# Windowed attention, layer norms and iteratively normalised mixing of residual streams

A Trainium2 kernel in raw Bass, and a series of changes to it. Each change is traced through the code, then its result is given.

`run_pairs` walks each engine through steps -2 to 18 of a software pipeline over 16 pairs of batch rows, with four groups per step, and `s.at(k)` names the neighbouring pairs a step also serves. The tensor engine writes projections to `a_ps` and `b_ps`, scores to `s_ps`, and outputs and logits to `o_ps`. The vector and scalar engines work on the softmax and the layer norms and do the copying out of PSUM, and the sync engine issues the loads, the stores to `xn_dram` and the copies into `v_bd`. Many buffers exist in twos by pair or group parity, and explicit semaphores, most of which count pairs or groups, order the hand-overs. After the pairs, `xr_all` is loaded from `xn_dram`, row and column normalisations run in three streams, and `run_mix` combines and stores the rows.

## The inputs

The reference program's inputs, by name, type and shape:

~~~text
x: float32 [32, 64, 512]
ctx_4096: float32 [32, 64, 512]
g_xattn: float32 [1]
g_ffn: float32 [1]
L0_xattn_Wq: float32 [64, 64]
L0_xattn_bq: float32 [64]
L0_xattn_Wk: float32 [64, 64]
L0_xattn_bk: float32 [64]
L0_xattn_Wv: float32 [64, 64]
L0_xattn_bv: float32 [64]
L0_xattn_Wo: float32 [64, 64]
L0_xattn_bo: float32 [64]
L0_ffn_W_res: float32 [16, 512]
L0_ffn_W_pre: float32 [4, 512]
L0_ffn_W_post: float32 [4, 512]
L0_ffn_H_res_base: float32 [4, 4]
L0_ffn_H_pre_base: float32 [4]
L0_ffn_H_post_base: float32 [4]
L0_ffn_gate: float32 [1]
L0_ffn_W_branch: float32 [128, 128]
~~~

## The kernel

This version passes the check below. Parts that the changes do not touch are left out, as marked.

~~~python
from contextlib import ExitStack
import numpy as np
import concourse.bass as bass
from concourse import mybir
F32 = mybir.dt.float32
BF16 = mybir.dt.bfloat16
ALU = mybir.AluOpType
ACT = mybir.ActivationFunctionType
AX = mybir.AxisListType
P = 128
B, C, T = 32, 64, 512
HEADS, WINDOW = 8, 16
HD = C // HEADS
SCALE = float(HD) ** -0.5
PAD = WINDOW // 2
U, V = 4, 4
TB = 32
NTB = T // TB
KW = 48
NBLK = NTB + 1
TP = NBLK * TB
VW = TB + 1
PAIRS = B // 2
GT = 4
NG = NTB // GT
GROUPS = PAIRS * NG
NS, DIM = 4, 128
NTOK = B * C
TILES = NTOK * NS // P
QT = P // TB
NLOG = NS * NS + 2 * NS
NG1 = NS + 1
ITERS = 50
TAU = 0.1
LN_EPS = 1e-5
RMS_EPS = 1.1920929e-07
NEG = -1e30
LIFT = 2.0 ** 100
LN_LIFT = 100 * float(np.log(2.0))
C_BQ, C_BK, C_BV, C_BO, C_GX, C_GF, C_GATE, C_BASE = 0, 1, 2, 3, 4, 5, 6, 7
NSMALL = C_BASE + NLOG
K_ID, K_MASK, K_TOK, K_HEAD = 0, P, P + KW, 2 * P + KW
NCONST = K_HEAD + V
NPICK = NS * P + 2 * (NS - 1)
HALVES = 2 * (ITERS - 1)
STREAMS = 3
UNROLL = 7
assert (ITERS - 1) % UNROLL == 0
class Step:
    def __init__(self, i, c, per=2):
        self.i, self.c, self.per, self.fixed = i, c, per, isinstance(i, int)
    def at(self, off):
        return Step(self.i, self.c + off, self.per)
    def exists(self):
        return not self.fixed or 0 <= self.p < PAIRS
    @property
    def p(self):
        return self.i * self.per + self.c
    @property
    def b(self):
        return self.c % 2
    @property
    def uses(self):
        return self.i * (self.per // 2) + (self.c // 2 + 1)
class Group:
    def __init__(self, step, g):
        self.step, self.g = step.at(g // NG), g % NG
    def at(self, off):
        return Group(self.step, self.g + off)
    def exists(self):
        return self.step.exists()
    @property
    def n(self):
        return self.step.i * (2 * NG) + (self.step.c * NG + self.g)
    @property
    def b(self):
        return self.g % 2
def build(nc, x, ctxin, small, consts, pick_rows, w4, wl, wb, out, xn_dram):
    with ExitStack() as ctx:
        def sb(name, shape, dt=F32):
            return ctx.enter_context(nc.sbuf_tensor(name, shape, dt))
        def pb(name, shape):
            return ctx.enter_context(nc.psum_tensor(name, shape, F32))
        def sem(name):
            return ctx.enter_context(nc.semaphore(name))
        def sem2(name):
            return [sem(f"{name}{b}") for b in range(2)]
# ... lines 88 to 118 left out
        x2 = [sb(f"x2_{b}", [P, T]) for b in range(2)]
        stats2 = sb("stats2", [P, 6])
        mv2 = [sb(f"mv2_{b}", [P, 2]) for b in range(2)]
        ln2 = [sb(f"ln2_{b}", [P, 4]) for b in range(2)]
        xn2 = [sb(f"xn2_{b}", [P, T]) for b in range(2)]
        mv_all = sb("mv_all", [P, PAIRS, 2])
        xr_all = sb("xr_all", [P, PAIRS, QT * DIM])
        xr_t = [sb(f"xr_t{b}", [P, QT * P]) for b in range(2)]
        z_all = sb("z_all", [P, PAIRS, QT * DIM])
        logit = sb("logit", [P, PAIRS, NLOG])
        s_ps = [pb(f"s_ps{b}", [P, 2, 512]) for b in range(2)]
        o_ps = pb("o_ps", [P, GT, 256])
        l_ps = o_ps[:, 0, U * VW:U * VW + NLOG]
        a_ps = pb("a_ps", [P, 512])
        b_ps = pb("b_ps", [P, 512])
        NZERO = 13
        small_ld, w_ld, const_ld, wf_ld = (sem(s) for s in ("small_ld", "w_ld", "const_ld", "wf_ld"))
        zeroed, cleared, const_rdy, gain_rdy, settled = (
            sem(s) for s in ("zeroed", "cleared", "const_rdy", "gain_rdy", "settled"))
        act_g, vec_g = sem("act_g"), sem("vec_g")
        x_ld, c_ld, r_ld = sem2("x_ld"), sem2("c_ld"), sem2("r_ld")
        vx, xn_st = sem2("vx"), sem2("xn_st")
        st1_raw, st1, ln1_a, y1, nw1, xn_rdy = (sem(s) for s in ("st1_raw", "st1", "ln1_a", "y1", "nw1", "xn_rdy"))
        q_mm, k_mm, v_mm, q_ev, k_ev, v_ev, vt = (sem(s) for s in ("q_mm", "k_mm", "v_mm", "q_ev", "k_ev", "v_ev", "vt"))
        sc, mx, sub, ex, tr, pv, dn, rd, ov, nrm = (
            sem(s) for s in ("sc", "mx", "sub", "ex", "tr", "pv", "dn", "rd", "ov", "nrm"))
        oc, wo, xres, x2_rdy = sem("oc"), sem("wo"), sem("xres"), sem("x2_rdy")
        st2_raw, st2, mvc, ln2_a, y2, nw2, xn2_rdy = (
            sem(s) for s in ("st2_raw", "st2", "mvc", "ln2_a", "y2", "nw2", "xn2_rdy"))
        xt_mm, xt_ev, l_mm, l_ev, z_mm, z_ev = (sem(s) for s in ("xt_mm", "xt_ev", "l_mm", "l_ev", "z_mm", "z_ev"))
        def settle(eng):
            eng.sem_inc(settled, 1)
        def run_pairs(eng, program, after_first=lambda: None):
            program(Step(-1, 0))
            after_first()
            program(Step(-1, 1))
            for i in (0, 1):
                for c in range(2):
                    program(Step(i, c))
            with eng.Fori(2, PAIRS // 2 - 1) as i:
                for c in range(2):
                    program(Step(i, c))
            for i in (PAIRS // 2 - 1, PAIRS // 2):
                for c in range(2):
                    program(Step(i, c))
            program(Step(PAIRS // 2 + 1, 0))
        def row(t, s):
            return t[:, bass.ds(s.p, 1), :].rearrange("p a n -> p (a n)")
        x_pair = x.rearrange("(q b) c t -> q (b c) t", b=2)
        ctx_pair = ctxin.rearrange("(q b) c t -> q (b c) t", b=2)
        xn_pair = xn_dram.rearrange("(q r) n -> q r n", r=P)
        xn_tile = xn_dram.rearrange("(q t r) (j n) -> q (r j) t n", t=QT, r=TB, j=NS)
        def pick(ap, s):
            return ap[bass.ds(s.p, 1)].rearrange("a r n -> (a r) n")
        def pick_tile(ap, s):
            return ap[bass.ds(s.p, 1)].rearrange("a r t n -> (a r) t n")
        hbd = [sb(f"hbd{b}", [P, QT, TB, NS]) for b in range(2)]
# ... lines 176 to 197 left out
        def over_j(t, g):
            return t[:, g].unsqueeze(3).broadcast_to([P, g.stop - g.start, NS, NS])
        def over_i(t, g):
            return t[:, g].unsqueeze(2).broadcast_to([P, g.stop - g.start, NS, NS])
        def cols(t, g):
            return t[:, g].rearrange("p a i j -> p a j i")
        def flat(t):
            return t[:].rearrange("p a b -> p (a b)") if len(t.shape) == 3 else t[:].rearrange("p a b c -> p (a b c)")
# ... lines 206 to 210 left out
        def run_mix(eng, program, per=2):
            for c in range(per):
                program(Step(0, c, per))
            with eng.Fori(1, PAIRS // per) as i:
                for c in range(per):
                    program(Step(i, c, per))
        def of_pair(t, s, cols):
            return t[:, :, bass.ds(s.p, 1), cols].rearrange("p t a k -> p t (a k)")
        def own_token(t, s):
            return of_pair(t, s, slice(0, NS)).unsqueeze(2).broadcast_to([P, QT, TB, NS])
        def tiles(t):
            return t.rearrange("p (t n) -> p t n", t=QT)
        def refine_and_apply(eng, s, mv, ln, step, src, dst, done):
            var, y, t = mv[:, 1:2], ln[:, 1:2], ln[:, 2:3]
            settle(eng)
            eng.tensor_scalar(t, var, LN_EPS, y, ALU.add, ALU.mult).then_inc(step, 1)
            eng.wait_ge(step, s.p * 3 + 1)
            settle(eng)
            eng.tensor_scalar(ln[:, 3:4], t, y, -0.5, ALU.mult, ALU.mult).then_inc(step, 1)
            eng.wait_ge(step, s.p * 3 + 2)
            settle(eng)
            eng.tensor_scalar(t, ln[:, 3:4], 1.5, y, ALU.add, ALU.mult).then_inc(step, 1)
            eng.wait_ge(step, s.p * 3 + 3)
            settle(eng)
            eng.tensor_scalar(dst, src, mv[:, 0:1], t, ALU.subtract, ALU.mult).then_inc(done, 1)
        def normalise_input(eng, s2):
            eng.wait_ge(y1, s2.p + 1)
            if s2.at(-2).exists():
                eng.wait_ge(q_mm, s2.p - 1)
            refine_and_apply(eng, s2, mv1[s2.b], ln1[s2.b], nw1, x_in[s2.b][:], xn[s2.b][:], xn_rdy)
        with nc.Block() as block:
            @block.sync
            def _(sp):
                def load_x(s):
                    sp.dma_start(x_in[s.b][:], pick(x_pair, s)).then_inc(x_ld[s.b], 16)
                def load_ctx(s):
                    sp.dma_start(ctx_in[s.b][:], pick(ctx_pair, s)).then_inc(c_ld[s.b], 16)
                load_x(Step(0, 0))
                sp.dma_start(small_sb[:], small).then_inc(small_ld, 16)
                sp.dma_start(w4_sb[:], w4).then_inc(w_ld, 16)
                load_ctx(Step(0, 0))
                sp.dma_start(consts_sb[:], consts).then_inc(const_ld, 16)
                load_x(Step(0, 1))
                load_ctx(Step(0, 1))
                sp.dma_start(wl_sb[:], wl).then_inc(wf_ld, 16)
                sp.dma_start(wb_sb[:], wb).then_inc(wf_ld, 16)
                sp.dma_start(pick_sb[:], pick_rows).then_inc(pick_ld, 16)
                def pair(s):
                    s2, s1, m1, m2 = s.at(2), s.at(1), s.at(-1), s.at(-2)
                    if s2.exists() and s.exists():
                        sp.wait_ge(xn_rdy, s.p + 1)
                        load_x(s2)
                        sp.wait_ge(v_mm, s.p + 1)
                        settle(sp)
                        load_ctx(s2)
                    if s.exists():
                        if m2.exists():
                            sp.wait_ge(x2_rdy, m2.p + 1)
                            settle(sp)
                        sp.dma_start(x_res[s.b][:], pick(x_pair, s)).then_inc(r_ld[s.b], 16)
                    if m2.exists():
                        sp.wait_ge(xn2_rdy, m2.p + 1)
                        sp.dma_start(pick(xn_pair, m2), xn2[m2.b][:]).then_inc(xn_st[m2.b], 16)
                    if s1.exists():
                        sp.wait_ge(vt, s1.p + 1)
                        settle(sp)
                        last = Group(s1.at(-2), NG - 1)
                        if s1.fixed and s1.p == 0:
                            sp.wait_ge(cleared, 3)
                        if last.exists():
                            sp.wait_ge(pv, last.n + 1)
                        for u in range(U):
                            r = slice(TB * u, TB * u + TB)
                            sp.dma_start(v_bd[s1.b][r, u, :, :], v_t[s1.b][r, :, :]).then_inc(vx[s1.b], 16)
                run_pairs(sp, pair)
                for stored in xn_st:
                    sp.wait_ge(stored, 16 * PAIRS // 2)
                for k in range(4):
                    q = slice(k * PAIRS // 4, (k + 1) * PAIRS // 4)
                    sp.dma_start(xr_all[:, q].rearrange("p q (t n) -> p q t n", t=QT),
                                 xn_tile[q].rearrange("q p t n -> p q t n")).then_inc(xr_all_ld, 16)
                def store(s):
                    sp.wait_ge(out_rdy, s.p + 1)
                    settle(sp)
                    sp.dma_start(pick_tile(out_rows, s), tiles(row(z_all, s))).then_inc(out_st, 16)
                run_mix(sp, store)
                sp.wait_ge(out_st, 16 * PAIRS)
            @block.tensor
            def _(pe):
                pe.wait_ge(w_ld, 16)
                def scores(n):
                    s = n.step
                    if n.g == 0 and s.fixed and s.p == 0:
                        pe.wait_ge(const_rdy, 2)
                        pe.wait_ge(zeroed, NZERO)
                        pe.wait_ge(const_ld, 16)
                    if n.g == 0:
                        pe.wait_ge(q_ev, s.p + 1)
                        pe.wait_ge(k_ev, s.p + 1)
                    if n.at(-2).exists():
                        pe.wait_ge(sub, n.n - 1)
                    for h in range(2):
                        bank = s_ps[n.b][:, h, 0:2 * V * KW]
                        pe.matmul(bank, ident_bf[:], mask_bf[:].unsqueeze(1).broadcast_to([P, 2 * V, KW]),
                                  start=True, stop=False, skip_group_check=True)
                        for e in range(2):
                            tb = n.g * GT + 2 * h + e
                            t0 = tb * TB
                            mm = pe.matmul(s_ps[n.b][:, h, e * V * KW:(e + 1) * V * KW],
                                           q_bd[s.b][:, tb].rearrange("p u t -> p (u t)"),
                                           k_bd[s.b][:, :, t0:t0 + KW], start=False, stop=(e == 1), skip_group_check=True)
                    mm.then_inc(sc, 1)
                def values(n):
                    s = n.step
                    if n.g == 0:
                        pe.wait_ge(vx[s.b], s.uses * 16 * U)
                    pe.wait_ge(tr, n.n + 1)
                    if n.at(-1).exists():
                        pe.wait_ge(ov, n.n)
                    for e in range(GT):
                        for k in range(2):
                            mm = pe.matmul(o_ps[:, e, 0:U * VW], prob_t[n.b][:, k, e, :],
                                           v_bd[s.b][:, :, n.g * GT + e + k, :], start=(k == 0), stop=(k == 1))
                    mm.then_inc(pv, 1)
                def rows_transposed(m, s1):
                    pe.wait_ge(xn2_rdy, m.p + 1)
                    if s1.exists():
                        pe.wait_ge(v_ev, s1.p + 1)
                    else:
                        pe.wait_ge(z_ev, m.p)
                    for j in range(NS):
                        mm = pe.transpose(a_ps[:, j * P:(j + 1) * P], xn2[m.b][:, j * P:(j + 1) * P], ident)
                    mm.then_inc(xt_mm, 1)
                def logits(m):
                    if m.fixed and m.p == 0:
                        pe.wait_ge(wf_ld, 32)
                    pe.wait_ge(xt_ev, m.p + 1)
                    before = Group(m, 3 * NG - 2)
                    pe.wait_ge(ov, before.n + 1 if before.exists() else GROUPS)
                    for j in range(NS):
                        mm = pe.matmul(l_ps, xr_t[m.b][:, j:QT * P:NS], wl_sb[:, j, :],
                                       start=(j == 0), stop=(j == NS - 1))
                    mm.then_inc(l_mm, 1)
                def branch(m, s1):
                    if s1.exists():
                        pe.wait_ge(q_ev, s1.p + 1)
                    for t in range(QT):
                        mm = pe.matmul(a_ps[:, t * DIM:(t + 1) * DIM], xr_t[m.b][:, t * P:(t + 1) * P], wb_sb[:],
                                       start=True, stop=True)
                    mm.then_inc(z_mm, 1)
                def pair(s):
                    s1, m1, m2, m3 = s.at(1), s.at(-1), s.at(-2), s.at(-3)
                    for g in range(NG):
                        n = Group(s, g)
                        if n.exists():
                            scores(n)
                        if g == 1 and m3.exists():
                            logits(m3)
                        if n.at(-2).exists():
                            values(n.at(-2))
                        if g == 3 and m2.exists():
                            rows_transposed(m2, s1)
                        if g == 3 and m1.exists():
                            pe.wait_ge(oc, m1.p + 1)
                            if s1.exists():
                                pe.wait_ge(k_ev, s1.p + 1)
                            pe.matmul(b_ps[:], w4_sb[:, 3, :], o_c[m1.b][:], start=True, stop=True).then_inc(wo, 1)
                        if g == 0 and s1.exists():
                            pe.wait_ge(xn_rdy, s1.p + 1)
                            if m3.exists():
                                pe.wait_ge(xt_ev, m3.p + 1)
                            elif s.exists():
                                pe.wait_ge(v_ev, s.p + 1)
                            pe.matmul(a_ps[:], w4_sb[:, 0, :], xn[s1.b][:], start=True, stop=True).then_inc(q_mm, 1)
                        if g == 1 and s1.exists():
                            pe.wait_ge(c_ld[s1.b], s1.uses * 16)
                            if m2.exists():
                                pe.wait_ge(x2_rdy, m2.p + 1)
                            elif s.exists():
                                pe.wait_ge(k_ev, s.p + 1)
                            pe.matmul(b_ps[:], w4_sb[:, 1, :], ctx_in[s1.b][:], start=True, stop=True).then_inc(k_mm, 1)
                        if g == 1 and m3.exists():
                            branch(m3, s1)
                        if g == 2 and s1.exists():
                            if m3.exists():
                                pe.wait_ge(z_ev, m3.p + 1)
                            else:
                                pe.wait_ge(q_ev, s1.p + 1)
                            pe.matmul(a_ps[:], w4_sb[:, 2, :], ctx_in[s1.b][:], start=True, stop=True).then_inc(v_mm, 1)
                run_pairs(pe, pair)
                pe.wait_ge(sub, GROUPS)
                pe.wait_ge(z_ev, PAIRS)
                pe.wait_ge(l_ev, PAIRS)
                def to_rows(src, n, dst, done):
                    for t in range(QT):
                        for j in range(NS):
                            c0 = t * P + NS - 1 - j
                            mm = pe.matmul(dst[:, t * PAIRS * n:(t + 1) * PAIRS * n].rearrange("p (a k) -> p a k", k=n),
                                           pick_sb[:, c0:c0 + P], src[:, :, j, :], start=(j == 0), stop=(j == NS - 1))
                    mm.then_inc(done, 1)
                def branch_mixed(s):
                    pe.wait_ge(g_rdy, s.p + 1)
                    if s.at(-2).exists():
                        pe.wait_ge(gz_ev, s.p - 1)
                    for t in range(QT):
                        mm = pe.matmul(m_ps[s.b][:, t * DIM:(t + 1) * DIM], gbd[s.b][:, t].rearrange("p a i -> p (a i)"),
                                       row(z_all, s)[:, t * DIM:(t + 1) * DIM], start=True, stop=True)
                    mm.then_inc(gz_mm, 1)
                def rows_mixed(s):
                    pe.wait_ge(h_rdy[s.b], s.uses)
                    if s.at(-4).exists():
                        pe.wait_ge(out_rdy, s.p - 3)
                    for t in range(QT):
                        mm = pe.matmul(m_ps[s.c % 4][:, t * DIM:(t + 1) * DIM],
                                       h_bd[s.c % 4][:, t].rearrange("p a i -> p (a i)"),
                                       row(xr_all, s)[:, t * DIM:(t + 1) * DIM], start=True, stop=True)
                    mm.then_inc(hx_mm, 1)
                pe.wait_ge(pick_ld, 16)
                pe.wait_ge(vec_b, VB["g"])
# ... lines 430 to 437 left out
            def _(v):
# ... lines 439 to 446 left out
                for t in prob:
                    v.memset(t[:, :, KW:2 * TB], 0.0).then_inc(zeroed, 1)
                def clear():
                    v.wait_ge(const_ld, 16)
                    v.tensor_copy(ident_bf[:], ident).then_inc(const_rdy, 1)
                    v.tensor_copy(mask_bf[:], consts_sb[:, K_MASK:K_MASK + KW]).then_inc(const_rdy, 1)
                    v.wait_ge(act_g, 3)
                    v.tensor_scalar(gains[:, 6:7], gains[:, 2:3], 1.0, None, ALU.add).then_inc(vec_g, 1)
                    v.wait_ge(vec_g, 1)
                    v.reciprocal(gains[:, 7:8], gains[:, 6:7]).then_inc(vec_g, 1)
# ... lines 457 to 469 left out
                def pair(s):
                    s2, s1, m1, m2, m3 = s.at(2), s.at(1), s.at(-1), s.at(-2), s.at(-3)
                    for g in range(NG):
                        n = Group(s, g)
                        if g == 3 and s2.fixed and s2.p == 0:
                            normalise_input(v, s2)
                        if g == 2 and s.fixed and s.p == PAIRS + 1:
                            deviations()
                        if g == 3 and m1.exists():
                            v.wait_ge(nrm, m1.p * NG + NG)
                            if m1.at(-2).exists():
                                v.wait_ge(wo, m1.p - 1)
                            v.transpose(o_c[m1.b][:], o_t[m1.b][:].rearrange("p a d -> p (a d)")).then_inc(oc, 1)
                        if n.exists():
                            scores = s_ps[n.b][:, :, 0:2 * V * KW].rearrange("p h (a k) -> p h a k", k=KW)
                            v.wait_ge(sc, n.n + 1)
                            v.tensor_reduce(negmax[n.b][:].rearrange("p (h a) -> p h a", h=2), scores,
                                            AX.X, ALU.max, negate=True).then_inc(mx, 1)
                            v.wait_ge(mx, n.n + 1)
                            if n.at(-2).exists():
                                v.wait_ge(tr, n.n - 1)
                            v.tensor_tensor(prob[n.b][:, :, 0:KW].rearrange("p (h a) k -> p h a k", h=2), scores,
                                            negmax[n.b][:].rearrange("p (h a) -> p h a", h=2).unsqueeze(3)
                                            .broadcast_to([P, 2, 2 * V, KW]), ALU.add).then_inc(sub, 1)
                        if g == 1 and m2.exists():
                            v.wait_ge(y2, m2.p + 1)
                            if m2.at(-2).exists():
                                v.wait_ge(xn_st[m2.b], (m2.uses - 1) * 16)
                                v.wait_ge(xt_mm, m2.p - 1)
                            refine_and_apply(v, m2, mv2[m2.b], ln2[m2.b], nw2, x2[m2.b][:], xn2[m2.b][:], xn2_rdy)
                        if n.at(-3).exists():
                            m = n.at(-3)
                            v.wait_ge(dn, m.n + 1)
                            if m.at(-2).exists():
                                v.wait_ge(nrm, m.n - 1)
                            v.reciprocal(rden[m.b][:], den[m.b][:]).then_inc(rd, 1)
                        if n.at(-1).exists():
                            m = n.at(-1)
                            v.wait_ge(ex, m.n + 1)
                            if m.at(-2).exists():
                                v.wait_ge(pv, m.n - 1)
                            v.transpose(prob_t[m.b][:].rearrange("p k e (a t) -> p k (e a) t", t=TB),
                                        prob[m.b][:].rearrange("p a (k s) -> p k a s", k=2)).then_inc(tr, 1)
                        if g == 2 and s2.exists():
                            v.wait_ge(x_ld[s2.b], s2.uses * 16)
                            if s.at(1).exists():
                                v.wait_ge(st1, s2.p)
                            v.bn_stats(stats1[:], x_in[s2.b][:]).then_inc(st1_raw, 1)
                            v.wait_ge(st1_raw, s2.p + 1)
                            if s.exists():
# ... lines 520 to 522 left out
                        if g == 3 and s1.exists():
                            v.wait_ge(v_ev, s1.p + 1)
                            if m1.exists():
                                v.wait_ge(vx[s1.b], (s1.uses - 1) * 16 * U)
                            v.transpose(v_t[s1.b][:, :, 0:TB], v_sb[s1.b][:].rearrange("p (a t) -> p a t", t=TB))\
                                .then_inc(vt, 1)
                        if g == 0 and m2.exists():
                            v.wait_ge(wo, m2.p + 1)
                            v.wait_ge(xres, m2.p + 1)
                            if m2.at(-2).exists():
                                v.wait_ge(xn2_rdy, m2.p - 1)
                            v.scalar_tensor_tensor(x2[m2.b][:], b_ps[:], gains[:, 0:1], x_res[m2.b][:],
                                                   ALU.mult, ALU.add).then_inc(x2_rdy, 1)
                            v.wait_ge(x2_rdy, m2.p + 1)
                            if m3.exists():
                                v.wait_ge(mvc, m2.p)
                            v.bn_stats(stats2[:], x2[m2.b][:]).then_inc(st2_raw, 1)
                            v.wait_ge(st2_raw, m2.p + 1)
                            settle(v)
                            v.bn_aggr(mv2[m2.b][:], stats2[:]).then_inc(st2, 1)
                            v.wait_ge(st2, m2.p + 1)
                            v.tensor_copy(row(mv_all, m2), mv2[m2.b][:]).then_inc(mvc, 1)
                n = [0]
                def link(ins, name=None):
                    n[0] += 1
                    ins.then_inc(vec_b, 1)
                    v.wait_ge(vec_b, n[0])
                    assert name is None or VB[name] == n[0], (name, n[0])
                def newton(arg, dst):
                    y, t, w = tok[:, 1, :], tok[:, 0, :], tok[:, 2, :]
                    link(v.tensor_tensor(t, arg, y, ALU.mult))
                    link(v.tensor_tensor(w, t, y, ALU.mult))
                    link(v.tensor_scalar(t, w, -0.5, 1.5, ALU.mult, ALU.add))
                    link(v.tensor_tensor(dst, t, y, ALU.mult))
                rstd, rrms, std, diag, w = (tok[:, k, :] for k in (3, 4, 5, 6, 7))
                var, mean = mv_all[:, :, 1], mv_all[:, :, 0]
                def deviations():
                    v.wait_ge(act_b, 2)
                    link(v.tensor_scalar(w, var, LN_EPS, None, ALU.add))
                    newton(w, rstd)
                    link(v.tensor_tensor(std, w, rstd, ALU.mult))
                    link(v.tensor_scalar(diag, std, gains[:, 5:6], None, ALU.add))
                    link(v.tensor_tensor(tok[:, 0, :], var, rstd, ALU.mult))
                    link(v.tensor_tensor(tok[:, 1, :], tok[:, 0, :], rstd, ALU.mult))
                    link(v.tensor_scalar(w, tok[:, 1, :], RMS_EPS, None, ALU.add), "w")
                    v.wait_ge(act_b, 4)
                    newton(w, rrms)
                run_pairs(v, pair, clear)
                v.wait_ge(l_ev, PAIRS)
                link(v.tensor_tensor(logit[:], logit[:], rrms.unsqueeze(2).broadcast_to([P, PAIRS, NLOG]), ALU.mult))
                link(v.tensor_tensor(logit[:], logit[:], small_sb[:, C_BASE:C_BASE + NLOG].unsqueeze(1)
                                     .broadcast_to([P, PAIRS, NLOG]), ALU.add))
                zl = logit[:, :, 0:NS * NS].rearrange("p a (i j) -> p a i j", i=NS)
                link(v.tensor_reduce(sums[:], zl, AX.X, ALU.max))
# ... lines 577 to 604 left out
                def sum_rows(k):
                    v.tensor_reduce(sums[:, streams[k]], m4[:, streams[k]], AX.X, ALU.add).then_inc(red[k], 1)
                def sum_cols(k):
                    v.tensor_reduce(sums[:, streams[k]], cols(m4, streams[k]), AX.X, ALU.add).then_inc(red[k], 1)
                def scale(k, n, over):
                    g = streams[k]
                    v.wait_ge(rec[k], n + 1)
                    v.tensor_tensor(m4[:, g], m4[:, g], over(recs, g), ALU.mult).then_inc(mul[k], 1)
# ... lines 613 to 629 left out
                def last(ins):
                    done[0] += 1
                    ins.then_inc(vec_b, 1)
                    v.wait_ge(vec_b, done[0])
# ... lines 634 to 639 left out
                def rows_out(s):
                    v.wait_ge(hx_mm, s.p + 1)
                    v.wait_ge(y_rdy, s.p + 1)
                    v.tensor_tensor(row(z_all, s), m_ps[s.c % 4], row(z_all, s), ALU.add).then_inc(out_rdy, 1)
                def mix_pair(s):
                    if s.b == 0:
                        if s.at(-4).exists():
                            v.wait_ge(hx_mm, s.p - 3)
                        v.tensor_tensor(h_bd[s.c % 4][:], tok_mask, own_token(h_row, s), ALU.mult).then_inc(h_rdy[0], 1)
                    if s.at(-3).exists():
                        rows_out(s.at(-3))
# ... lines 651 to 654 left out
            def _(a):
# ... lines 656 to 660 left out
                def pair(s):
                    s2, s1, m2, m3 = s.at(2), s.at(1), s.at(-2), s.at(-3)
                    for g in range(NG):
                        n = Group(s, g)
                        if g == 1 and s1.exists():
                            a.wait_ge(q_mm, s1.p + 1)
                            if s1.fixed and s1.p < 2:
                                a.wait_ge(cleared if s1.p else zeroed, 3 if s1.p else NZERO)
                            if s1.at(-2).exists():
                                a.wait_ge(sc, s1.at(-1).p * NG)
                            for u in range(U):
                                r = slice(TB * u, TB * u + TB)
# ... lines 673 to 676 left out
                        if g == 2 and m3.exists():
                            a.wait_ge(z_mm, m3.p + 1)
                            a.copy(row(z_all, m3), a_ps[:]).then_inc(z_ev, 1)
                        if g == 2 and s1.exists():
                            a.wait_ge(k_mm, s1.p + 1)
# ... lines 682 to 684 left out
                            for h in range(V):
                                ins = a.activation(k_bd[s1.b][:, h, PAD:PAD + T], b_ps[:], ACT.Identity,
                                                   scale=head_mask[:, h:h + 1], bias=bk_head[:, h:h + 1])
                            ins.then_inc(k_ev, 1)
                        if g == 3 and s1.exists():
                            a.wait_ge(v_mm, s1.p + 1)
# ... lines 691 to 694 left out
                        if g == 3 and s2.exists():
                            a.wait_ge(st1, s2.p + 1)
                            if s.exists():
                                a.wait_ge(xn_rdy, s.p + 1)
                            a.activation(ln1[s2.b][:, 0:1], mv1[s2.b][:, 1:2], ACT.Ln, bias=LN_EPS).then_inc(ln1_a, 1)
                            a.wait_ge(ln1_a, s2.p + 1)
                            a.activation(ln1[s2.b][:, 1:2], ln1[s2.b][:, 0:1], ACT.Exp, scale=-0.5).then_inc(y1, 1)
                        if g == 3 and m2.exists():
                            a.wait_ge(xt_mm, m2.p + 1)
                            if m2.at(-2).exists():
                                a.wait_ge(z_mm, m2.p - 1)
                            a.copy(xr_t[m2.b][:].rearrange("p (k j) -> p j k", j=NS),
                                   a_ps[:].rearrange("p (j k) -> p j k", j=NS)).then_inc(xt_ev, 1)
                        if g == 2 and s.fixed and s.p == PAIRS + 1:
                            deviations()
                        if n.exists():
                            a.wait_ge(sub, n.n + 1)
                            a.activation(prob[n.b][:, :, 0:KW], prob[n.b][:, :, 0:KW], ACT.Exp, scale=SCALE).then_inc(ex, 1)
                        if g == 1 and m3.exists():
                            a.wait_ge(l_mm, m3.p + 1)
                            if n.at(-2).exists():
                                a.wait_ge(pv, n.n - 1)
                            a.copy(row(logit, m3), l_ps).then_inc(l_ev, 1)
                        if n.at(-2).exists():
                            m = n.at(-2)
                            a.wait_ge(pv, m.n + 1)
                            if m.at(-2).exists():
                                a.wait_ge(rd, m.n - 1)
                            o_all = o_ps[:, :, 0:U * VW].rearrange("p e (u w) -> p e u w", w=VW)
                            a.copy(den[m.b][:], o_all[:, :, :, TB]).then_inc(dn, 1)
                            if m.g == 0 and m.step.at(-2).exists():
                                a.wait_ge(oc, m.step.p - 1)
                            for h in range(V):
                                r = slice(TB * h, TB * h + TB)
                                dst = o_t[m.step.b][r, m.g * GT * U:(m.g + 1) * GT * U, :]
                                ins = a.copy(dst.rearrange("p (e u) d -> p e u d", u=U),
                                             o_all[r, :, :, h * HD:(h + 1) * HD])
                            ins.then_inc(ov, 1)
                        if g == 0 and m2.exists():
                            a.wait_ge(st2, m2.p + 1)
                            if m2.at(-2).exists():
                                a.wait_ge(xn2_rdy, m2.p - 1)
                            a.activation(ln2[m2.b][:, 0:1], mv2[m2.b][:, 1:2], ACT.Ln, bias=LN_EPS).then_inc(ln2_a, 1)
                            a.wait_ge(ln2_a, m2.p + 1)
                            a.activation(ln2[m2.b][:, 1:2], ln2[m2.b][:, 0:1], ACT.Exp, scale=-0.5).then_inc(y2, 1)
                done = [0]
                def answer(ins):
                    done[0] += 1
                    ins.then_inc(act_b, 1)
                    return done[0]
                def after(name):
                    a.wait_ge(vec_b, VB[name])
                def ln_exp(src, bias):
                    a.wait_ge(act_b, answer(a.activation(tok[:, 0, :], src, ACT.Ln, bias=bias)))
                    answer(a.activation(tok[:, 1, :], tok[:, 0, :], ACT.Exp, scale=-0.5))
                def deviations():
                    a.wait_ge(mvc, PAIRS)
                    ln_exp(mv_all[:, :, 1], LN_EPS)
                    after("w")
                    ln_exp(tok[:, 7, :], 0.0)
                run_pairs(a, pair)
                after("z_sub")
                answer(a.activation(e4[:], m4[:], ACT.Exp, scale=1.0 / TAU))
                after("gates_sub")
                answer(a.activation(gates[:], gates[:], ACT.Exp))
                after("row_sum")
                answer(a.activation(lns[:], sums[:], ACT.Ln))
# ... lines 762 to 767 left out
                def logs(k, n):
                    g = streams[k]
                    a.wait_ge(red[k], n + 1)
                    a.activation(lns[:, g], sums[:, g], ACT.Ln, scale=1.0 / LIFT).then_inc(lnd[k], 1)
                def reciprocals(k, n):
                    g = streams[k]
                    a.wait_ge(lnd[k], n + 1)
                    a.activation(recs[:, g], lns[:, g], ACT.Exp, scale=-1.0).then_inc(rec[k], 1)
                def iteration(it):
                    for half in range(2):
                        n = it * 2 + half
                        logs(0, n)
                        logs(1, n)
                        reciprocals(0, n)
                        reciprocals(1, n)
                        logs(2, n)
                        reciprocals(2, n)
                def copy_branch(s):
                    a.wait_ge(gz_mm, s.p + 1)
                    a.copy(row(z_all, s), m_ps[s.b]).then_inc(gz_ev, 1)
                def seven(i, copies=False):
                    for it in range(UNROLL):
                        iteration(i * UNROLL + it)
                        if copies and it % 2 == 0:
                            copy_branch(Step(i, it // 2 - 8, 4))
# ... lines 793 to 826 left out
                def branch_coefficients(s):
                    if s.at(-2).exists():
                        pool.wait_ge(gz_mm, s.p - 1)
                    pool.tensor_tensor(gbd[s.b][:], tok_mask, own_token(g_row, s), ALU.mult).then_inc(g_rdy, 1)
                    if s.at(-2).exists():
                        add_mean(s.at(-2))
                def add_mean(s):
                    pool.wait_ge(gz_ev, s.p + 1)
                    y = tiles(row(z_all, s))
                    pool.tensor_tensor(y, y, of_pair(g_row, s, slice(NS, NG1)).broadcast_to([P, QT, DIM]),
                                       ALU.add).then_inc(y_rdy, 1)
# ... lines 838 to 843 left out
                def row_coefficients(s):
                    if s.b == 1:
                        if s.at(-4).exists():
                            pool.wait_ge(hx_mm, s.p - 3)
                        pool.tensor_tensor(h_bd[s.c % 4][:], tok_mask, own_token(h_row, s), ALU.mult)\
                            .then_inc(h_rdy[1], 1)
                run_mix(pool, row_coefficients, 4)
VB = {"w": 10, "z_sub": 18, "gates_sub": 20, "row_sum": 21, "col_sub": 24, "col_sum": 27, "col_ln": 30, "g": 32, "h": 34}
def kernel(**inputs):
# ... lines 853 to 887 left out
    aps = [nc.dram_tensor(k, val.shape, F32, kind="ExternalInput").ap() for k, val in arrays.items()]
    out = nc.dram_tensor("out", (B, C, T), F32, kind="ExternalOutput").ap()
    xn_dram = nc.dram_tensor("xn_scratch", (NTOK, T), F32, kind="Internal").ap()
# ... lines 891 to 894 left out
~~~

## The check

Each version is built for the chip and then run in the instruction-level simulator with its race detector on. The run must end, and the outputs must be finite and agree with the reference within bounds. A version can fail by a data race (a PSUM bank conflict among them), a semaphore race, a deadlock, NaN or inf, wrong values, a read of memory that it has not written, or a refusal by the build. The simulator fills memory that was never written with NaN and refuses most reads of bytes that still belong to an earlier tile.

## Change 1, to the kernel above

~~~diff
--- before.py
+++ after.py
@@ -122,6 +122,7 @@
         ln2 = [sb(f"ln2_{b}", [P, 4]) for b in range(2)]
         xn2 = [sb(f"xn2_{b}", [P, T]) for b in range(2)]
         mv_all = sb("mv_all", [P, PAIRS, 2])
+        xr = [sb(f"xr{b}", [P, QT, DIM]) for b in range(2)]
         xr_all = sb("xr_all", [P, PAIRS, QT * DIM])
         xr_t = [sb(f"xr_t{b}", [P, QT * P]) for b in range(2)]
         z_all = sb("z_all", [P, PAIRS, QT * DIM])
@@ -136,7 +137,7 @@
         zeroed, cleared, const_rdy, gain_rdy, settled = (
             sem(s) for s in ("zeroed", "cleared", "const_rdy", "gain_rdy", "settled"))
         act_g, vec_g = sem("act_g"), sem("vec_g")
-        x_ld, c_ld, r_ld = sem2("x_ld"), sem2("c_ld"), sem2("r_ld")
+        x_ld, c_ld, r_ld, xr_ld = sem2("x_ld"), sem2("c_ld"), sem2("r_ld"), sem2("xr_ld")
         vx, xn_st = sem2("vx"), sem2("xn_st")
         st1_raw, st1, ln1_a, y1, nw1, xn_rdy = (sem(s) for s in ("st1_raw", "st1", "ln1_a", "y1", "nw1", "xn_rdy"))
         q_mm, k_mm, v_mm, q_ev, k_ev, v_ev, vt = (sem(s) for s in ("q_mm", "k_mm", "v_mm", "q_ev", "k_ev", "v_ev", "vt"))
@@ -271,6 +272,12 @@
                     if m2.exists():
                         sp.wait_ge(xn2_rdy, m2.p + 1)
                         sp.dma_start(pick(xn_pair, m2), xn2[m2.b][:]).then_inc(xn_st[m2.b], 16)
+                    if m2.exists():
+                        sp.wait_ge(xn_st[m2.b], m2.uses * 16)
+                        settle(sp)
+                        if m2.at(-2).exists():
+                            sp.wait_ge(xt_mm, m2.p - 1)
+                        sp.dma_start(xr[m2.b][:], pick_tile(xn_tile, m2)).then_inc(xr_ld[m2.b], 16)
                     if s1.exists():
                         sp.wait_ge(vt, s1.p + 1)
                         settle(sp)
@@ -333,13 +340,13 @@
                                            v_bd[s.b][:, :, n.g * GT + e + k, :], start=(k == 0), stop=(k == 1))
                     mm.then_inc(pv, 1)
                 def rows_transposed(m, s1):
-                    pe.wait_ge(xn2_rdy, m.p + 1)
+                    pe.wait_ge(xr_ld[m.b], m.uses * 16)
                     if s1.exists():
                         pe.wait_ge(v_ev, s1.p + 1)
                     else:
                         pe.wait_ge(z_ev, m.p)
-                    for j in range(NS):
-                        mm = pe.transpose(a_ps[:, j * P:(j + 1) * P], xn2[m.b][:, j * P:(j + 1) * P], ident)
+                    for t in range(QT):
+                        mm = pe.transpose(a_ps[:, t * P:(t + 1) * P], xr[m.b][:, t, :], ident)
                     mm.then_inc(xt_mm, 1)
                 def logits(m):
                     if m.fixed and m.p == 0:
@@ -368,13 +375,16 @@
                             logits(m3)
                         if n.at(-2).exists():
                             values(n.at(-2))
-                        if g == 3 and m2.exists():
+                        draining = s.fixed and s.p >= PAIRS
+                        if g == 3 and m2.exists() and not draining:
                             rows_transposed(m2, s1)
                         if g == 3 and m1.exists():
                             pe.wait_ge(oc, m1.p + 1)
                             if s1.exists():
                                 pe.wait_ge(k_ev, s1.p + 1)
                             pe.matmul(b_ps[:], w4_sb[:, 3, :], o_c[m1.b][:], start=True, stop=True).then_inc(wo, 1)
+                        if g == 3 and m2.exists() and draining:
+                            rows_transposed(m2, s1)
                         if g == 0 and s1.exists():
                             pe.wait_ge(xn_rdy, s1.p + 1)
                             if m3.exists():
@@ -495,7 +505,6 @@
                             v.wait_ge(y2, m2.p + 1)
                             if m2.at(-2).exists():
                                 v.wait_ge(xn_st[m2.b], (m2.uses - 1) * 16)
-                                v.wait_ge(xt_mm, m2.p - 1)
                             refine_and_apply(v, m2, mv2[m2.b], ln2[m2.b], nw2, x2[m2.b][:], xn2[m2.b][:], xn2_rdy)
                         if n.at(-3).exists():
                             m = n.at(-3)
@@ -703,8 +712,7 @@
                             a.wait_ge(xt_mm, m2.p + 1)
                             if m2.at(-2).exists():
                                 a.wait_ge(z_mm, m2.p - 1)
-                            a.copy(xr_t[m2.b][:].rearrange("p (k j) -> p j k", j=NS),
-                                   a_ps[:].rearrange("p (j k) -> p j k", j=NS)).then_inc(xt_ev, 1)
+                            a.copy(xr_t[m2.b][:], a_ps[:]).then_inc(xt_ev, 1)
                         if g == 2 and s.fixed and s.p == PAIRS + 1:
                             deviations()
                         if n.exists():
~~~

The change loads each pair's normalised rows, just stored to `xn_dram`, back into new `xr` buffers, transposes from these, and while draining puts the `wo` matmul before `rows_transposed`. Two things are to be checked: whether each load into `xr` starts only after its store has landed and the buffer's last transpose has read it, and whether `xr_t` keeps the column order that `logits` and `branch` read.

After each store of `xn2[m2.b]` the sync engine waits `xn_st[m2.b]` for `m2.uses * 16` before it issues the load. So only one store is in flight per semaphore, and the Trainium skill's DMA page states that the full 16 means all data has landed. The load also waits `xt_mm` for `m2.p - 1`, which counts the transposes through pair `m2.p - 2`, the buffer's last reader. The transposes wait `xr_ld[m.b]` for `m.uses * 16`. Only the store still reads `xn2`, and the vector engine's `xn_st` wait covers it. No circle forms: `xn2_rdy` for `m2` comes from group 1, the transposes run in group 3, and the draining `wo` matmul needs only `oc`.

`xn_tile` puts stream j of row r in tile t on partition 4r + j of `xr[m.b][:, t, :]`. Its transpose lands in column 128t + 4r + j of `a_ps`, which is 4k + j for token k = 32t + r. The plain copy keeps that column. `logits` slices `j:QT * P:NS`, stream j of all 128 tokens, and `branch` slices tile t, as both require.

Verdict: it passes the check.

Result: the version passed the check.

## Change 2, to the kernel above

~~~diff
--- before.py
+++ after.py
@@ -341,12 +341,11 @@
                     for j in range(NS):
                         mm = pe.transpose(a_ps[:, j * P:(j + 1) * P], xn2[m.b][:, j * P:(j + 1) * P], ident)
                     mm.then_inc(xt_mm, 1)
-                def logits(m):
+                def logits(m, outputs):
                     if m.fixed and m.p == 0:
                         pe.wait_ge(wf_ld, 32)
                     pe.wait_ge(xt_ev, m.p + 1)
-                    before = Group(m, 3 * NG - 2)
-                    pe.wait_ge(ov, before.n + 1 if before.exists() else GROUPS)
+                    pe.wait_ge(ov, outputs)
                     for j in range(NS):
                         mm = pe.matmul(l_ps, xr_t[m.b][:, j:QT * P:NS], wl_sb[:, j, :],
                                        start=(j == 0), stop=(j == NS - 1))
@@ -364,17 +363,22 @@
                         n = Group(s, g)
                         if n.exists():
                             scores(n)
-                        if g == 1 and m3.exists():
-                            logits(m3)
+                        draining = s.fixed and s.p >= PAIRS
+                        if g == 1 and m3.exists() and not draining:
+                            logits(m3, Group(m3, 3 * NG - 2).n + 1)
                         if n.at(-2).exists():
                             values(n.at(-2))
-                        if g == 3 and m2.exists():
+                        if g == 1 and m3.exists() and draining:
+                            logits(m3, GROUPS)
+                        if g == 3 and m2.exists() and not draining:
                             rows_transposed(m2, s1)
                         if g == 3 and m1.exists():
                             pe.wait_ge(oc, m1.p + 1)
                             if s1.exists():
                                 pe.wait_ge(k_ev, s1.p + 1)
                             pe.matmul(b_ps[:], w4_sb[:, 3, :], o_c[m1.b][:], start=True, stop=True).then_inc(wo, 1)
+                        if g == 3 and m2.exists() and draining:
+                            rows_transposed(m2, s1)
                         if g == 0 and s1.exists():
                             pe.wait_ge(xn_rdy, s1.p + 1)
                             if m3.exists():
@@ -510,6 +514,12 @@
                                 v.wait_ge(pv, m.n - 1)
                             v.transpose(prob_t[m.b][:].rearrange("p k e (a t) -> p k (e a) t", t=TB),
                                         prob[m.b][:].rearrange("p a (k s) -> p k a s", k=2)).then_inc(tr, 1)
+                        if g == 1 and m2.exists():
+                            v.wait_ge(y2, m2.p + 1)
+                            if m2.at(-2).exists():
+                                v.wait_ge(xn_st[m2.b], (m2.uses - 1) * 16)
+                                v.wait_ge(xt_mm, m2.p - 1)
+                            refine_and_apply(v, m2, mv2[m2.b], ln2[m2.b], nw2, x2[m2.b][:], xn2[m2.b][:], xn2_rdy)
                         if g == 2 and s2.exists():
                             v.wait_ge(x_ld[s2.b], s2.uses * 16)
                             if s.at(1).exists():
@@ -705,15 +715,19 @@
                                 a.wait_ge(z_mm, m2.p - 1)
                             a.copy(xr_t[m2.b][:].rearrange("p (k j) -> p j k", j=NS),
                                    a_ps[:].rearrange("p (j k) -> p j k", j=NS)).then_inc(xt_ev, 1)
+                        if g == 3 and s.fixed and s.p == PAIRS + 1:
+                            after("w")
+                            ln_exp(tok[:, 7, :], 0.0)
                         if g == 2 and s.fixed and s.p == PAIRS + 1:
-                            deviations()
+                            a.wait_ge(mvc, PAIRS)
+                            ln_exp(mv_all[:, :, 1], LN_EPS)
                         if n.exists():
                             a.wait_ge(sub, n.n + 1)
                             a.activation(prob[n.b][:, :, 0:KW], prob[n.b][:, :, 0:KW], ACT.Exp, scale=SCALE).then_inc(ex, 1)
-                        if g == 1 and m3.exists():
+                        draining = s.fixed and s.p >= PAIRS
+                        if g == 1 and m3.exists() and not draining:
                             a.wait_ge(l_mm, m3.p + 1)
-                            if n.at(-2).exists():
-                                a.wait_ge(pv, n.n - 1)
+                            a.wait_ge(pv, n.n - 1)
                             a.copy(row(logit, m3), l_ps).then_inc(l_ev, 1)
                         if n.at(-2).exists():
                             m = n.at(-2)
@@ -730,6 +744,9 @@
                                 ins = a.copy(dst.rearrange("p (e u) d -> p e u d", u=U),
                                              o_all[r, :, :, h * HD:(h + 1) * HD])
                             ins.then_inc(ov, 1)
+                        if g == 1 and m3.exists() and draining:
+                            a.wait_ge(l_mm, m3.p + 1)
+                            a.copy(row(logit, m3), l_ps).then_inc(l_ev, 1)
                         if g == 0 and m2.exists():
                             a.wait_ge(st2, m2.p + 1)
                             if m2.at(-2).exists():
@@ -747,11 +764,6 @@
                 def ln_exp(src, bias):
                     a.wait_ge(act_b, answer(a.activation(tok[:, 0, :], src, ACT.Ln, bias=bias)))
                     answer(a.activation(tok[:, 1, :], tok[:, 0, :], ACT.Exp, scale=-0.5))
-                def deviations():
-                    a.wait_ge(mvc, PAIRS)
-                    ln_exp(mv_all[:, :, 1], LN_EPS)
-                    after("w")
-                    ln_exp(tok[:, 7, :], 0.0)
                 run_pairs(a, pair)
                 after("z_sub")
                 answer(a.activation(e4[:], m4[:], ACT.Exp, scale=1.0 / TAU))
~~~

The change reorders the drain steps of `logits`, `rows_transposed` and the `l_ps` copy, splits the scalar engine's `deviations`, and adds a `refine_and_apply` call after the `prob_t` transpose. Two things are to be checked: whether `logits` writes `l_ps` only when the outputs in `o_ps` have been copied out, and whether `nw2` and `xn2_rdy` advance per pair by the counts their waits expect.

Outside draining, `Group(m3, 3 * NG - 2).n + 1` is 4s - 1 for step s, and the last `values` issued before `logits` was for group 4s - 2. While draining, `values(63)` goes first and `logits` waits for `ov` at 64; the scalar engine copies group 63 out before it waits on `l_mm`. `l_ps` is written only after the outputs have been copied out, so this place holds.

`refine_and_apply` adds 3 to `nw2` and 1 to `xn2_rdy`, and its waits assume one call per pair. The old call behind `sub` stays, so the vector engine makes two. At step 2, group 1, for pair 0, the first call ends with a `tensor_scalar` that reads `t`, column 2 of `ln2[0]`, and increments `xn2_rdy`. The last `nw2` wait, for 3, comes before it.

The second call's `y2` wait is already met, and between the two calls no vector wait names `xn2_rdy`. Its first instruction rewrites `t` unordered with that read. Then `nw2` waits for 1, 2 and 3 pass at once, so a chip can read `t` stale, and `xn2_rdy` counts double; both come after the rewrite.

Verdict: it fails with a data race.

Result: the version failed with a data race.

~~~text
RaceCondition: Single-core race (core 0)
WRITE(ln2_0) without proper synchronization with prior op READ(ln2_0) which is DVE instruction #81, but this WRITE is only synchronized with DVE instructions through #80.
Prior Instruction I-1595 : DVE TensorScalarPtr out=[dt.float32@xn2_0_set:[[512, 128], [1, 512]]] in=[dt.float32@x2_0_set:[[512, 128], [1, 512]], dt.float32@mv2_0_set:[[2, 128], [1, 1]], dt.float32@ln2_0_set+2:[[4, 128], [1, 1]]] op0=AluOpType.subtract reverse0=False op1=AluOpType.mult reverse1=False apply_transpose=False is_tensor_scalar_addr=False is_scalar_tensor_tensor=False is_tensor_tensor_scan=False negate_second_output=False  update:S[xn2_rdy]++1
[cut]
~~~

## Change 3, on top of change 1

~~~diff
--- before.py
+++ after.py
@@ -290,8 +290,6 @@
                             r = slice(TB * u, TB * u + TB)
                             sp.dma_start(v_bd[s1.b][r, u, :, :], v_t[s1.b][r, :, :]).then_inc(vx[s1.b], 16)
                 run_pairs(sp, pair)
-                for stored in xn_st:
-                    sp.wait_ge(stored, 16 * PAIRS // 2)
                 for k in range(4):
                     q = slice(k * PAIRS // 4, (k + 1) * PAIRS // 4)
                     sp.dma_start(xr_all[:, q].rearrange("p q (t n) -> p q t n", t=QT),
@@ -345,8 +343,8 @@
                         pe.wait_ge(v_ev, s1.p + 1)
                     else:
                         pe.wait_ge(z_ev, m.p)
-                    for t in range(QT):
-                        mm = pe.transpose(a_ps[:, t * P:(t + 1) * P], xr[m.b][:, t, :], ident)
+                    for j in range(NS):
+                        mm = pe.transpose(a_ps[:, j * P:(j + 1) * P], xn2[m.b][:, j * P:(j + 1) * P], ident)
                     mm.then_inc(xt_mm, 1)
                 def logits(m):
                     if m.fixed and m.p == 0:
~~~

The change makes `rows_transposed` read `xn2` instead of `xr`, and drops the sync engine's closing waits on `xn_st`. Two things are to be checked: whether `xn2` is rewritten only after the transposes that read it are done, and whether the plain copy into `xr_t` leaves the columns in the order that `logits` and `branch` read.

The vector engine's only direct guard on rewriting `xn2[m2.b]` is `xn_st` at `(m2.uses - 1) * 16`, which covers the store but not the transposes. It also waits for `y2` at `m2.p + 1`. The scalar engine issues that `y2` at group 0 of step `m2.p + 2`, after its wait for `xt_mm` at `m2.p - 1` in group 3 of step `m2.p`. The transposes of pair `m2.p - 2` are therefore done before the rewrite, and this place holds. The dropped closing waits open nothing, since `pair` waits `xn_st[m2.b]` after every store.

The transposes now write stream j of token k to column 128j + k of `a_ps`. In the version it starts from, the scalar engine's copy is `a.copy(xr_t[m2.b][:], a_ps[:])`, which reorders nothing. `logits` slices `j:QT * P:NS` and expects token k in column 4k + j. That column holds stream k // 32 of token 4(k % 32) + j. `branch` takes columns 128t to 128t + 127 as tile t and gets stream t of all tokens instead. Logits and branch outputs are computed from the wrong rows.

Verdict: it gives wrong values.

Result: the version gave wrong values.

~~~text
output 0 (32, 64, 512): relative error 4.112e-01 (under 2e-2 is asked for); farthest at (10, 42, 197): 2.4309699535369873 for 6.76407527923584
~~~

## Change 4, to the kernel above

~~~diff
--- before.py
+++ after.py
@@ -341,7 +341,7 @@
                     for j in range(NS):
                         mm = pe.transpose(a_ps[:, j * P:(j + 1) * P], xn2[m.b][:, j * P:(j + 1) * P], ident)
                     mm.then_inc(xt_mm, 1)
-                def logits(m):
+                def logits(m, outputs):
                     if m.fixed and m.p == 0:
                         pe.wait_ge(wf_ld, 32)
                     pe.wait_ge(xt_ev, m.p + 1)
@@ -364,10 +364,13 @@
                         n = Group(s, g)
                         if n.exists():
                             scores(n)
-                        if g == 1 and m3.exists():
-                            logits(m3)
+                        draining = s.fixed and s.p >= PAIRS
+                        if g == 1 and m3.exists() and not draining:
+                            logits(m3, Group(m3, 3 * NG - 2).n + 1)
                         if n.at(-2).exists():
                             values(n.at(-2))
+                        if g == 1 and m3.exists() and draining:
+                            logits(m3, GROUPS)
                         if g == 3 and m2.exists():
                             rows_transposed(m2, s1)
                         if g == 3 and m1.exists():
@@ -491,12 +494,6 @@
                             v.tensor_tensor(prob[n.b][:, :, 0:KW].rearrange("p (h a) k -> p h a k", h=2), scores,
                                             negmax[n.b][:].rearrange("p (h a) -> p h a", h=2).unsqueeze(3)
                                             .broadcast_to([P, 2, 2 * V, KW]), ALU.add).then_inc(sub, 1)
-                        if g == 1 and m2.exists():
-                            v.wait_ge(y2, m2.p + 1)
-                            if m2.at(-2).exists():
-                                v.wait_ge(xn_st[m2.b], (m2.uses - 1) * 16)
-                                v.wait_ge(xt_mm, m2.p - 1)
-                            refine_and_apply(v, m2, mv2[m2.b], ln2[m2.b], nw2, x2[m2.b][:], xn2[m2.b][:], xn2_rdy)
                         if n.at(-3).exists():
                             m = n.at(-3)
                             v.wait_ge(dn, m.n + 1)
@@ -510,6 +507,12 @@
                                 v.wait_ge(pv, m.n - 1)
                             v.transpose(prob_t[m.b][:].rearrange("p k e (a t) -> p k (e a) t", t=TB),
                                         prob[m.b][:].rearrange("p a (k s) -> p k a s", k=2)).then_inc(tr, 1)
+                        if g == 1 and m2.exists():
+                            v.wait_ge(y2, m2.p + 1)
+                            if m2.at(-2).exists():
+                                v.wait_ge(xn_st[m2.b], (m2.uses - 1) * 16)
+                                v.wait_ge(xt_mm, m2.p - 1)
+                            refine_and_apply(v, m2, mv2[m2.b], ln2[m2.b], nw2, x2[m2.b][:], xn2[m2.b][:], xn2_rdy)
                         if g == 2 and s2.exists():
                             v.wait_ge(x_ld[s2.b], s2.uses * 16)
                             if s.at(1).exists():
@@ -710,10 +713,10 @@
                         if n.exists():
                             a.wait_ge(sub, n.n + 1)
                             a.activation(prob[n.b][:, :, 0:KW], prob[n.b][:, :, 0:KW], ACT.Exp, scale=SCALE).then_inc(ex, 1)
-                        if g == 1 and m3.exists():
+                        draining = s.fixed and s.p >= PAIRS
+                        if g == 1 and m3.exists() and not draining:
                             a.wait_ge(l_mm, m3.p + 1)
-                            if n.at(-2).exists():
-                                a.wait_ge(pv, n.n - 1)
+                            a.wait_ge(pv, n.n - 1)
                             a.copy(row(logit, m3), l_ps).then_inc(l_ev, 1)
                         if n.at(-2).exists():
                             m = n.at(-2)
@@ -730,6 +733,9 @@
                                 ins = a.copy(dst.rearrange("p (e u) d -> p e u d", u=U),
                                              o_all[r, :, :, h * HD:(h + 1) * HD])
                             ins.then_inc(ov, 1)
+                        if g == 1 and m3.exists() and draining:
+                            a.wait_ge(l_mm, m3.p + 1)
+                            a.copy(row(logit, m3), l_ps).then_inc(l_ev, 1)
                         if g == 0 and m2.exists():
                             a.wait_ge(st2, m2.p + 1)
                             if m2.at(-2).exists():
~~~

The change moves the drain-step `logits` behind `values` and the `l_ps` copy behind the output copies, gives `logits` an `outputs` parameter, and moves `refine_and_apply` behind the `prob_t` transpose. Two things are to be checked: whether the `ov` wait inside `logits` covers the last group that `values` wrote to `o_ps`, and whether the later `xn2_rdy` leaves no cycle of waits among the engines.

The new argument `outputs` is never used: the body of `logits` still computes `before = Group(m, 3 * NG - 2)`. At step 16, group 1, the tensor engine now runs `values(63)` and then `logits` for pair 13. `before` is group 2 of step 15, number 62, so the wait is `ov` at 63. `values(63)` already waited for that same 63, and `xt_ev` reached 14 in group 3 of step 15. Nothing holds the logit matmuls until group 63 is copied out.

The scalar engine meanwhile passes `pv` at 64 and `rd` at 62 and reads `o_ps` into `den`. `l_ps` is columns 132 to 155 of `o_ps[:, 0]`, in the bank that this read also uses, over all 128 partitions. The Trainium skill's PSUM page says disjoint columns of one bank and quadrant still collide.

The later `xn2_rdy` closes no circle: the vector waits before it need tensor work only up to group 1, while `rows_transposed` needs it in group 3. The unordered write and read of the `o_ps` bank at step 16 remain.

Verdict: it fails with a data race.

Result: the version failed with a data race.

~~~text
PsumBankConflict: PSUM bank conflict (core 0): Activation READ(o_ps) and the earlier PE WRITE(o_ps) both use PSUM bank 4, partitions 0-31, and nothing orders them: the earlier instruction is PE instruction #1123 and engine Activation is only synchronized with PE instructions through #1119. Two engines may not access one 2048-byte PSUM bank within the same 32-partition quadrant at the same time, reads included and whether or not their bytes overlap (here partitions 0-127 on PE and 0-127 on Activation): the bank is one single-ported RAM per partition and the hardware does not arbitrate. On trn2 the NEFF runs to completion and NRT reports TRAINIUM_NC_ERROR_TYPE_PSUM_COLLISION (NRT_EXEC_COMPLETED_WITH_ERR, code 1004), a colliding read can return corrupted data and a colliding Activation or DVE write is mostly dropped; measured for every pairing of a PE write, an Activation read or write and a DVE read or write in one block, clean across quadrants and across banks. Order the two with a semaphore wait, or put them on different banks. (neuron-cc's scheduler fences such pairs, in a pass concourse does not run; Tile serializes the accesses to each PSUM bank.)
[cut]
~~~

## Change 5, on top of change 1

~~~diff
--- before.py
+++ after.py
@@ -290,8 +290,6 @@
                             r = slice(TB * u, TB * u + TB)
                             sp.dma_start(v_bd[s1.b][r, u, :, :], v_t[s1.b][r, :, :]).then_inc(vx[s1.b], 16)
                 run_pairs(sp, pair)
-                for stored in xn_st:
-                    sp.wait_ge(stored, 16 * PAIRS // 2)
                 for k in range(4):
                     q = slice(k * PAIRS // 4, (k + 1) * PAIRS // 4)
                     sp.dma_start(xr_all[:, q].rearrange("p q (t n) -> p q t n", t=QT),
~~~

The change removes the sync engine's two waits on `xn_st` between `run_pairs` and the loads of `xr_all`. Two things are to be checked: whether the wait on `xn_st[m2.b]` inside `pair` stands for the full completion of each store to `xn_dram`, and whether `run_pairs` gives the sync engine a step in which each pair, the last two included, is `m2`.

In the version it starts from, `pair` issues the store of `xn2[m2.b]` with 16 on `xn_st[m2.b]` and then runs `sp.wait_ge(xn_st[m2.b], m2.uses * 16)` on the same engine. Each semaphore gets 16 per store and `m2.uses` counts the stores on it, this one included. The sync engine stops there each time, so a later store cannot fill the count early. The Trainium skill's DMA page states that only the full 16 means the data has landed, so passing the wait means this store and all before it are in `xn_dram`.

`run_pairs` gives steps -2 to 3, then 4 to 13 in the loop, then 14 to 17 and 18. `m2` is two behind, and `m2.exists()` holds in steps 2 to 17, so pairs 0 to 15 each have their turn. Pair 14 is `m2` in step 16 and pair 15 in step 17; both have `uses` equal to 8 and wait for 128. That equals the removed `16 * PAIRS // 2`, and the four `xr_all` loads follow on the same engine, so every row they read has landed.

Verdict: it passes the check.

Result: the version passed the check.
